# A change to a kernel

A Trainium2 kernel in raw Bass. Each change is traced through the code before it is run; then its result is given, and at the end why.

## The inputs

From the reference program:

~~~python
kernel_name = 'mk_xattn_ffn_d2_seqx_r4_d37f6e'
~~~

The reference program's inputs, by name, type and shape:

~~~text
x: float32 [8, 512, 256]
ctx_1024: float32 [8, 512, 256]
L0_xattn_ig_kernel: float32 [768, 4]
L0_xattn_ig_bias: float32 [4]
L0_xattn_fg_kernel: float32 [768, 4]
L0_xattn_fg_bias: float32 [4]
L0_xattn_outnorm_weight: float32 [4, 64]
L0_ffn_w1: float32 [256, 1024]
L0_ffn_b1: float32 [1024]
L0_ffn_w2: float32 [1024, 256]
L0_ffn_b2: float32 [256]
L1_xattn_W_Query: float32 [256, 1024]
L1_xattn_W_Key: float32 [256, 1024]
L1_xattn_W_Value: float32 [256, 1024]
L1_xattn_W_Output: float32 [1024, 256]
L1_xattn_B_Query: float32 [1024]
L1_xattn_B_Key: float32 [1024]
L1_xattn_B_Value: float32 [1024]
L1_xattn_B_Output: float32 [256]
L1_ffn_gate_w: float32 [8, 256]
L1_ffn_w1: float32 [8, 256, 256]
L1_ffn_w2: float32 [8, 256, 256]
~~~

## The kernel

This version passes the check below. Parts that the changes do not touch are left out, as marked.

~~~python
from contextlib import ExitStack
import concourse.bass as bass
from concourse import mybir
F32 = mybir.dt.float32
BF16 = mybir.dt.bfloat16
I32 = mybir.dt.int32
U32 = mybir.dt.uint32
ALU = mybir.AluOpType
ACT = mybir.ActivationFunctionType
AX = mybir.AxisListType
ds = bass.ds
P = 128
B, S, D = 8, 512, 256
N = B * S
TPB = S // P
NT = N // P
DC = D // P
MH, MD = 4, 64
F = 1024
FC = F // P
# ... lines 21 to 23 left out
CAP = N // E
# ... lines 25 to 30 left out
def sems(ctx, nc, phase, names):
    return {n: ctx.enter_context(nc.semaphore(f"{phase}_{n}")) for n in names.split()}
def wait_apart(eng, sem, value):
    eng.wait_ge(sem, value)
    eng.nop(nofuse=True)
def norm_batch_dve(dve, s, i, x_all, tmp, wait_free):
    for t in range(TPB):
        ins = dve.bn_stats(tmp["stats"][:, t, :], x_all[:, ds(i * TPB + t, 1), :].rearrange("p a d -> p (a d)"))
    ins.then_inc(s["stats"], 1)
    wait_apart(dve, s["stats"], i + 1)
    for t in range(TPB):
        ins = dve.bn_aggr(tmp["mv"][:, t, :], tmp["stats"][:, t, :])
    ins.then_inc(s["mv"], 1)
    dve.wait_ge(s["mv"], i + 1)
    dve.tensor_scalar(tmp["ve"][:, :], tmp["mv"][:, :, 1], LN_EPS, None, ALU.add).then_inc(s["ve"], 1)
    wait_free()
    dve.wait_ge(s["rstd"], i + 1)
    for t in range(TPB):
        ins = dve.tensor_scalar(tmp["xn"][:, t, :], x_all[:, ds(i * TPB + t, 1), :].rearrange("p a d -> p (a d)"),
                                tmp["mv"][:, t, 0:1], tmp["rstd"][:, t:t + 1], ALU.subtract, ALU.mult)
    ins.then_inc(s["xn"], 1)
def norm_batch_pool(pool, s, i, tmp, minus_half):
    wait_apart(pool, s["ve"], i + 1)
    pool.tensor_tensor(tmp["rstd"][:, :], tmp["ve"][:, :], minus_half[:, 0:TPB], ALU.pow).then_inc(s["rstd"], 1)
def norm_tmp(sb, count):
    return [{"stats": sb(f"stats{n}", [P, TPB, 6], F32), "mv": sb(f"mv{n}", [P, TPB, 2], F32),
             "ve": sb(f"ve{n}", [P, TPB], F32), "rstd": sb(f"rstd{n}", [P, TPB], F32),
             "xn": sb(f"xn{n}", [P, TPB, D], F32)} for n in range(count)]
def allocator(ctx, nc, phase):
    def sb(name, shape, dt):
        return ctx.enter_context(nc.sbuf_tensor(f"{phase}_{name}", shape, dt))
    return sb
def setup(nc, c, x, x_all):
    with ExitStack() as ctx:
        s = sems(ctx, nc, "st", "x zero fill")
        with nc.Block() as block:
            @block.sync
            def _(sp):
                xv = x.rearrange("b (t p) d -> p (b t) d", p=P)
                for i in range(B):
                    sp.dma_start(x_all[:, i * TPB:(i + 1) * TPB, :], xv[:, i * TPB:(i + 1) * TPB, :]).then_inc(s["x"], 16)
                sp.wait_ge(s["x"], 16 * B)
# ... lines 73 to 97 left out
def mlstm_gates(nc, c, x_all, xnT_all, ctxT_all, cols, gate_rows, max_rows, ctx_in, ig_kernel, ig_bias, fg_kernel,
# ... lines 99 to 101 left out
    with ExitStack() as ctx:
        sb = allocator(ctx, nc, "mg")
        tmp = norm_tmp(sb, 2)
        ctx_s = sb("ctx", [P, 2, TPB, D], F32)
# ... lines 106 to 111 left out
        ps = ctx.enter_context(nc.psum_tensor("mg_ps", [P, 8, 512], F32))
        XN_BANK, CTX_BANK, GATE_BANK, COL_BANK = 0, 2, 4, 6
        s = sems(ctx, nc, "mg", "w bias wset gw ctx0 ctx1 stats mv ve rstd xn xn_turned ctx_turned xnT ctxT gates own own_stored "
                 "ig_in fg_in rows act_rows cols_ps cols max_stored")
        cv = ctx_in.rearrange("b (t p) d -> b p t d", p=P)
        ident = c["ident"]
        BANKS_FREE = 2
        with nc.Block() as block:
            @block.sync
            def _(sp):
# ... lines 122 to 135 left out
                sp.dma_start(gbias[0:MH, :], ig_bias.rearrange("(h a) -> h a", a=1)).then_inc(s["bias"], 16)
                sp.dma_start(gbias[32:32 + MH, :], fg_bias.rearrange("(h a) -> h a", a=1)).then_inc(s["bias"], 16)
# ... lines 138 to 152 left out
            def _(pool):
                pool.memset(gbias[:, :], 0.0).then_inc(s["wset"], 1)
                with pool.Fori(0, B // 2) as pair:
                    for par in range(2):
                        norm_batch_pool(pool, s, pair * 2 + par, tmp[par], c["minus_half"])
            @block.tensor
            def _(pe):
                def turn(i, par):
                    pe.wait_ge(s["xn"], i + 1)
                    pe.wait_ge(s["xnT"], i)
                    for k in range(DC):
                        for t in range(TPB):
                            ins = pe.transpose(ps[:, XN_BANK + k, P * t:P * t + P],
                                               tmp[par]["xn"][:, t, P * k:P * k + P], ident[:, :])
                    ins.then_inc(s["xn_turned"], 1)
                    pe.wait_ge(s[f"ctx{par}"], 16 * (i // 2 + 1))
                    pe.wait_ge(s["ctxT"], i)
                    for k in range(DC):
                        for t in range(TPB):
                            ins = pe.transpose(ps[:, CTX_BANK + k, P * t:P * t + P], ctx_s[:, par, t, P * k:P * k + P],
                                               ident[:, :])
                    ins.then_inc(s["ctx_turned"], 1)
# ... lines 175 to 201 left out
            def _(act):
                def keep_turned(i):
                    act.wait_ge(s["xn_turned"], i + 1)
                    for k in range(DC):
                        ins = act.copy(xnT_all[:, k, ds(i * S, S)], ps[:, XN_BANK + k, :])
                    ins.then_inc(s["xnT"], 1)
                    act.wait_ge(s["ctx_turned"], i + 1)
                    for k in range(DC):
                        ins = act.copy(ctxT_all[:, k, ds(i * S, S)], ps[:, CTX_BANK + k, :])
                    ins.then_inc(s["ctxT"], 1)
                def keep_gates(i, par):
                    act.wait_ge(s["gates"], i + 1)
                    act.activation(own[:, ds(i, 1), :].rearrange("h a n -> h (a n)"), ps[0:GW, GATE_BANK + par, :],
                                   ACT.Identity, bias=gbias[:, :]).then_inc(s["own"], 1)
                act.wait_ge(s["bias"], 32)
# ... lines 217 to 227 left out
                act.activation(lfg[:, :], efg[:, :], ACT.Ln, bias=1.0).then_inc(s["act_rows"], 1)
# ... lines 229 to 231 left out
            def _(dve):
                dve.sem_inc(s["own"], BANKS_FREE)
# ... lines 234 to 236 left out
                for half in range(2):
# ... lines 238 to 240 left out
                    dve.tensor_tensor(dst[:, DC:2 * DC, :], src[:, DC:2 * DC, :], src[:, 2 * DC:3 * DC, :],
                                      ALU.add).then_inc(s["gw"], 1)
                norm_batch_dve(dve, s, 0, x_all, tmp[0], lambda: None)
                norm_batch_dve(dve, s, 1, x_all, tmp[1], lambda: None)
                with dve.Fori(1, B // 2) as pair:
                    for par in range(2):
                        i = pair * 2 + par
                        norm_batch_dve(dve, s, i, x_all, tmp[par], lambda: dve.wait_ge(s["xn_turned"], i - 1))
# ... lines 249 to 265 left out
def mlstm_mix(nc, c, x_all, xnT_all, ctxT_all, cols, max_rows, ctx_in, outnorm):
    OFF = [0, 512, 896, 1152]
    LEN = [S - P * t for t in range(TPB)]
    PACK = sum(LEN)
    U = MH * B
    with ExitStack() as ctx:
        sb = allocator(ctx, nc, "mm")
# ... lines 273 to 279 left out
        hT = sb("hT", [MD + 1, 2, S], F32)
# ... lines 281 to 284 left out
        ps = ctx.enter_context(nc.psum_tensor("mm_ps", [P, 8, 512], F32))
        M_BANK, C_BANK, H_BANK, TURN_BANK = 0, 2, 5, 7
        s = sems(ctx, nc, "mm", "w ones qkT mrow vaug m_ps d_exp d_masked c_ps c pv hT h_turned hs fin fin_pow out")
# ... lines 288 to 306 left out
        def wait_count(eng, sem, value):
            if not isinstance(value, int) or value > 0:
                eng.wait_ge(sem, value)
        with nc.Block() as block:
            @block.sync
            def _(sp):
                def load(i, par):
                    sp.dma_start(mrow[:, par, :], max_rows[ds(i, 1), :, :].rearrange("a h n -> (a h) n")
                                 ).then_inc(s["mrow"], 16)
                    sp.dma_start(qT[:, par, :, :], xnT_all[:, :, ds(i * S, S)]).then_inc(s["qkT"], 16)
                    sp.dma_start(kT[:, par, :, :], ctxT_all[:, :, ds(i * S, S)]).then_inc(s["qkT"], 16)
                    for t in range(TPB):
                        sp.dma_start(vaug[:, par, t, :, 0:MD], cv[ds(i, 1), :, t, :].rearrange(
                            "a p (h d) -> p (a h) d", h=MH)).then_inc(s["vaug"], 16)
                load(0, 0)
                row = outnorm.rearrange("h d -> (h d)").rearrange("(a n) -> a n", a=1)
                sp.dma_start(w_row[:, :], row.broadcast_to([P, D])).then_inc(s["w"], 16)
                sp.wait_ge(s["pv"], 1)
                load(1, 1)
                with sp.Fori(0, B // 2 - 1) as pair:
                    for par in range(2):
                        i = pair * 2 + par + 2
                        sp.wait_ge(s["pv"], MH * (i - 1) + 1)
                        load(i, par)
            @block.tensor
            def _(pe):
# ... lines 333 to 337 left out
                def turn_head(u, i, par, h):
                    wait_count(pe, s["hs"], u)
                    wait_apart(pe, s["hT"], u + 1)
# ... lines 341 to 344 left out
                def scores(u, i, par, h):
                    pe.wait_ge(s["qkT"], 32 * (i + 1))
                    lo = MD * (h % 2)
                    for t in range(TPB):
                        bank, at = (t, 0) if t < 3 else (2, LEN[2])
# ... lines 350 to 356 left out
                def values(u, i, par, h):
                    pe.wait_ge(s["vaug"], 16 * TPB * (i + 1))
                    wait_count(pe, s["hT"], u - 1)
                    pe.wait_ge(s["c"], u * 3 + 3)
                    for t in range(TPB):
                        ins = pe.matmul(ps[0:MD + 1, H_BANK + h % 2, P * t:S], vaug[:, par, t, h, :],
# ... lines 363 to 374 left out
            def _(act):
                def decay(u, i, par, h):
                    act.wait_ge(s["m_ps"], u + 1)
                    wait_count(act, s["c"], u * 3 - 3)
                    for t in range(TPB):
                        ins = act.activation(Dm[:, h % 2, OFF[t]:OFF[t] + LEN[t]], ps[:, M_BANK + h % 2, P * t:S],
                                             ACT.Exp, scale=-1.0, bias=cols[:, 0, t, ds(u, 1)])
                    ins.then_inc(s["d_exp"], 1)
                def keep_outputs(u, i, par, h):
                    act.wait_ge(s["pv"], u + 1)
                    wait_count(act, s["h_turned"], u - 1)
                    act.copy(hT[:, h % 2, :], ps[0:MD + 1, H_BANK + h % 2, :]).then_inc(s["hT"], 1)
# ... lines 387 to 394 left out
            def _(pool):
# ... lines 396 to 401 left out
                def add_heads(i):
                    wait_apart(pool, s["fin"], 11 * i + 11)
                    pool.tensor_tensor(nrm[:, 7, :], nrm[:, 6, :], c["minus_half"][:, 0:MH * TPB],
# ... lines 405 to 412 left out
                    xv = x_all[:, ds(i * TPB, TPB), :].rearrange("p t (h d) -> p h t d", h=MH)
                    pool.tensor_tensor(xv, xv, hv, ALU.add).then_inc(s["out"], 1)
# ... lines 415 to 425 left out
            def _(dve):
                def weigh(u, i, par, h):
                    dve.wait_ge(s["d_masked"], TPB * (u + 1))
                    wait_count(dve, s["pv"], u - 1)
                    for bank in range(3):
                        dve.wait_ge(s["c_ps"], u * 3 + bank + 1)
                        lo, n = OFF[bank], (LEN[bank] if bank < 2 else LEN[2] + LEN[3])
                        dve.scalar_tensor_tensor(out=C[:, h % 2, lo:lo + n], in0=ps[:, C_BANK + bank, 0:n],
                                                 scalar=MD ** -0.5, in1=Dm[:, h % 2, lo:lo + n],
                                                 op0=ALU.mult, op1=ALU.mult).then_inc(s["c"], 1)
                def keep_head(u, i, par, h):
                    dve.wait_ge(s["h_turned"], u + 1)
                    dve.tensor_copy(hs[:, par, h, :, :], ps[:, TURN_BANK, 0:TPB * (MD + 1)].rearrange(
                        "p (t d) -> p t d", t=TPB)).then_inc(s["hs"], 1)
                def finish_heads(i, par, part):
# ... lines 441 to 443 left out
                    if part == 0:
# ... lines 445 to 450 left out
                        fin(dve.tensor_tensor(n0, n0, cols[:, 1, :, ds(i * MH, MH)].rearrange("p t h -> p h t"),
                                              ALU.max), 2)
                        fin(dve.tensor_scalar(nrm[:, 1, :], nrm[:, 0, :], MIX_EPS, None, ALU.add), 3)
# ... lines 454 to 456 left out
                    elif part == 1:
                        fin(dve.tensor_reduce(nrm[:, 3, :], hw[:, :, :], AX.X, ALU.add), 6)
                        fin(dve.tensor_scalar(nrm[:, 4, :], nrm[:, 3, :], 1.0 / MD, None, ALU.mult), 7)
                        fin(dve.tensor_tensor(hw[:, :, :], hw[:, :, :], wide(4), ALU.subtract), 8)
                    else:
                        fin(dve.tensor_tensor(sq[:, :, :], hw[:, :, :], hw[:, :, :], ALU.mult), 9)
                        fin(dve.tensor_reduce(nrm[:, 5, :], sq[:, :, :], AX.X, ALU.add), 10)
                        fin(dve.tensor_scalar(nrm[:, 6, :], nrm[:, 5, :], 1.0 / MD, MIX_EPS, ALU.mult, ALU.add), 11)
# ... lines 465 to 472 left out
def norm_and_turn(nc, c, phase, x_all, xnT_all, rows=None):
    with ExitStack() as ctx:
        sb = allocator(ctx, nc, phase)
        tmp = norm_tmp(sb, 1)[0]
        ps = ctx.enter_context(nc.psum_tensor(f"{phase}_ps", [P, DC, 512], F32))
        s = sems(ctx, nc, phase, "stats mv ve rstd xn turned out stored")
        FREE_AT_START = "turned stored out".split()
        with nc.Block() as block:
            @block.gpsimd
            def _(pool):
                with pool.Fori(0, B) as i:
                    norm_batch_pool(pool, s, i, tmp, c["minus_half"])
            @block.vector
            def _(dve):
                for name in FREE_AT_START:
                    dve.sem_inc(s[name], 1)
                with dve.Fori(0, B) as i:
                    def wait_free():
                        dve.wait_ge(s["turned"], i + 1)
                        if rows is not None:
                            dve.wait_ge(s["stored"], 16 * i + 1)
                    norm_batch_dve(dve, s, i, x_all, tmp, wait_free)
            @block.tensor
            def _(pe):
                with pe.Fori(0, B) as i:
                    pe.wait_ge(s["xn"], i + 1)
                    pe.wait_ge(s["out"], i + 1)
                    for k in range(DC):
                        for t in range(TPB):
                            ins = pe.transpose(ps[:, k, P * t:P * t + P], tmp["xn"][:, t, P * k:P * k + P],
                                               c["ident"][:, :])
                    ins.then_inc(s["turned"], 1)
            @block.scalar
            def _(act):
                with act.Fori(0, B) as i:
                    act.wait_ge(s["turned"], i + 2)
                    for k in range(DC):
                        ins = act.copy(xnT_all[:, k, ds(i * S, S)], ps[:, k, :])
                    ins.then_inc(s["out"], 1)
            if rows is not None:
                @block.sync
                def _(sp):
                    rv = rows.rearrange("(b t p) d -> b p t d", p=P, t=TPB)
                    with sp.Fori(0, B) as i:
                        sp.wait_ge(s["xn"], i + 1)
                        sp.dma_start(rv[ds(i, 1), :, :, 0:D].rearrange("a p t d -> p (a t) d"),
                                     tmp["xn"][:, :, :]).then_inc(s["stored"], 16)
                    sp.wait_ge(s["stored"], 16 * B + 1)
# ... lines 521 to 534 stand in the diff
                sp.dma_start(w1_s[:, :, :], w1.rearrange("(c p) f -> p c f", p=P)).then_inc(s["w"], 16)
# ... lines 536 to 582 stand in the diff
    F32R = mybir.dt.float32r
    with ExitStack() as ctx:
        sb = allocator(ctx, nc, "at")
        w_next = sb("w_next", [P, 3, DC, P], F32)
        b_next = sb("b_next", [P, 3], F32)
        w_s = sb("w", [P, 3, DC, P], F32)
        b_s = sb("b", [P, 3], F32)
        wo_s = sb("wo", [P, HP, D], F32)
        bo_s = sb("bo", [P, D], F32)
        q2 = sb("q2", [P, 2, 2, S], F32R)
        k_own = sb("k_own", [P, 2, S], F32R)
        k2 = sb("k2", [P, 2, 2, 2, S], F32R)
        vT = sb("vT", [P, S], F32)
        V = sb("V", [P, 2, TPB, P], F32)
        Pr = sb("Pr", [P, 4, S], F32)
        PT = sb("PT", [P, 2, 2, TPB, S], F32)
        oT = sb("oT", [P, S], F32)
        nmax = sb("nmax", [P, 4], F32)
        rsum = sb("rsum", [P, 4], F32)
        rinv = sb("rinv", [P, 4], F32)
        ps = ctx.enter_context(nc.psum_tensor("at_ps", [P, 8, 512], F32))
        S_BANK, T_BANK, A_BANK, O_BANK, Y_BANK = 0, 2, 4, 6, 7
        s = sems(ctx, nc, "at", "w wo bo scaled q_ps qh ql k_ps kh kl k2 v_ps vT vturned V s_ps nmax exp rinv pn t_ps "
                 "pt_v pt_a pv oT y_ps x bo_add")
        w_dram = [W.rearrange("(c p) n -> p c n", p=P) for W in (Wq, Wk, Wv)]
# ... lines 608 to 613 left out
        def every_unit(eng, body, begin_pair=None):
            body(0, 0, first=True)
            with eng.Fori(0, HP - 1) as hp:
                if begin_pair:
                    begin_pair(hp)
                with eng.Fori(0, B // 2 - 1) as pair:
# ... lines 620 to 623 left out
            with eng.Fori(0, B // 2 - 1) as pair:
                body(pair * 2 + (U - B + 1), 1)
                body(pair * 2 + (U - B + 2), 0)
            body(U - 1, 1, last=True)
            body(U, 0, drain=True)
        def wait_turned_copies(eng, u, n):
            eng.wait_ge(s["pt_v"], u * BY_DVE[NBL] + BY_DVE[n])
            if BY_ACT[n]:
                eng.wait_ge(s["pt_a"], u * BY_ACT[NBL] + BY_ACT[n])
        with nc.Block() as block:
            @block.sync
            def _(sp):
                def load_qkv(hp):
                    for k in range(3):
                        sp.dma_start(w_next[:, k, :, :], w_dram[k][:, :, ds(hp * P, P)]).then_inc(s["w"], 16)
                        sp.dma_start(b_next[:, k:k + 1], b_dram[k][:, ds(hp, 1)], allow_slow_non_contiguous=True
# ... lines 640 to 649 left out
                sp.dma_start(bo_s[:, :], Bo.rearrange("(a d) -> a d", a=1).broadcast_to([P, D])).then_inc(s["bo"], 16)
                double_keys(0, 0)
                def body(u, par, first=False, last=False, switch=None, drain=False):
                    if drain or last:
# ... lines 654 to 660 left out
            def _(pe):
                def project(u, k):
                    src = xnT_all if k == 0 else ctxT_all
# ... lines 664 to 671 left out
                    for d in range(DC):
                        ins = pe.matmul(ps[:, A_BANK + k % 2, :], w_s[:, k, d, :], src[:, d, ds(b * S, S)],
                                        start=d == 0, stop=d == DC - 1)
                    ins.then_inc(s[("q_ps", "k_ps", "v_ps")[k]], 1)
                def turn_values(u):
                    pe.wait_ge(s["vT"], u + 1)
                    pe.wait_ge(s["kl"], u + 1)
                    for t in range(TPB):
                        ins = pe.transpose(ps[:, A_BANK + 1, P * t:P * t + P], vT[:, P * t:P * t + P], c["ident"][:, :])
                    ins.then_inc(s["vturned"], 1)
                def score(u, par, j, first):
                    if j >= 2 or not first:
# ... lines 684 to 692 left out
                def turn(u, j, first=False):
                    pe.wait_ge(s["pn"], NBL * u + j + 1)
                    if j >= 2:
                        wait_turned_copies(pe, u, j - 1)
                    elif not first:
                        wait_turned_copies(pe, u - 1, NBL - 1 + j)
                    for t in range(TPB):
                        ins = pe.transpose(ps[:, T_BANK + j % 2, P * t:P * t + P], Pr[:, j % 4, P * t:P * t + P],
                                           c["ident"][:, :])
                    ins.then_inc(s["t_ps"], 1)
# ... lines 703 to 712 left out
                def output(u, half):
# ... lines 714 to 716 left out
                    for t in (2 * half, 2 * half + 1):
                        ins = pe.matmul(ps[:, Y_BANK - half, D * (t % 2):D * (t % 2) + D], oT[:, P * t:P * t + P],
                                        wo_s[:, ds(u // B, 1), :].rearrange("p a d -> p (a d)"), start=True, stop=True)
                    ins.then_inc(s["y_ps"], 1)
                def body(u, par, first=False, last=False, switch=None, drain=False):
                    for j in range(NBL):
                        if not drain:
                            score(u, par, j, first)
                        if j >= 2 and not drain:
                            turn(u, j - 2, first)
                        if j < 2 and not first:
                            turn(u - 1, NBL - 2 + j)
                        if j < 3 and not last and not drain:
                            project(u + 1, j)
                        if j in (3, 4) and not first:
                            weigh_values(u - 1, 1 - par, j - 3)
                        if j == 5 and not last and not drain:
                            turn_values(u + 1)
                        if j in (6, 7) and not first:
# ... lines 736 to 741 left out
            def _(act):
                def queries(u, par):
                    act.wait_ge(s["q_ps"], u + 1)
                    for h in range(2):
                        own = slice(AD * h, AD * h + AD)
                        ins = act.activation(q2[own, par, h, :], ps[own, A_BANK, :], ACT.Identity, bias=b_s[own, 0:1])
# ... lines 748 to 754 left out
                def values(u):
                    act.wait_ge(s["v_ps"], u + 1)
                    act.wait_ge(s["vturned"], u)
                    act.activation(vT[:, :], ps[:, A_BANK, :], ACT.Identity, bias=b_s[:, 2:3]).then_inc(s["vT"], 1)
                def body(u, par, first=False, last=False, switch=None, drain=False):
                    ahead = not last and not drain
                    for j in range(NBL):
                        if not drain:
# ... lines 763 to 765 left out
                            act.activation(Pr[:, j % 4, :], ps[:, S_BANK + j % 2, :], ACT.Exp,
                                           bias=nmax[:, j % 4:j % 4 + 1], accum_out=rsum[:, j % 4:j % 4 + 1]
# ... lines 768 to 774 left out
                        if j == 5 and not first:
                            act.wait_ge(s["pv"], u)
                            act.copy(oT[:, :], ps[:, O_BANK, :]).then_inc(s["oT"], 1)
# ... lines 778 to 789 left out
            def _(pool):
                def body(u, par, first=False, last=False, switch=None, drain=False):
                    if drain:
                        return
                    for j in range(NBL):
                        wait_apart(pool, s["rinv"], NBL * u + j + 1)
                        pool.tensor_scalar(Pr[:, j % 4, :], Pr[:, j % 4, :], rinv[:, j % 4:j % 4 + 1], 1.0,
                                           ALU.mult, ALU.mult).then_inc(s["pn"], 1)
                every_unit(pool, body)
            @block.vector
            def _(dve):
# ... lines 801 to 808 left out
                def keys(u):
                    dve.wait_ge(s["kh"], u + 1)
                    dve.scalar_tensor_tensor(out=k_own[:, 1, :], in0=ps[:, A_BANK + 1, :], scalar=b_s[:, 1:2],
                                             in1=k_own[:, 0, :], op0=ALU.add, op1=ALU.subtract).then_inc(s["kl"], 1)
# ... lines 813 to 830 left out
                def add_out(u, half):
                    dve.wait_ge(s["y_ps"], 2 * u + half + 1)
                    xv = x_all[:, ds((u % B) * TPB + 2 * half, 2), :].rearrange("p t d -> p (t d)")
                    dve.tensor_tensor(xv, ps[:, Y_BANK - half, :], xv, ALU.add).then_inc(s["x"], 1)
# ... lines 835 to 840 left out
                def body(u, par, first=False, last=False, switch=None, drain=False):
                    ahead = not last and not drain
# ... lines 843 to 874 left out
                with dve.Fori(0, NT) as t:
                    xv = x_all[:, ds(t, 1), :].rearrange("p a d -> p (a d)")
                    dve.tensor_tensor(xv, xv, bo_s[:, :], ALU.add).then_inc(s["bo_add"], 1)
def router(nc, c, xnT_all, gate_w, rows, prob, final, idx_get, idx_put, valid):
    with ExitStack() as ctx:
        sb = allocator(ctx, nc, "ro")
# ... lines 881 to 887 left out
        before = sb("before", [P, NT, E], F32)
# ... lines 889 to 897 left out
        step = sb("step", [P, E], F32)
# ... lines 899 to 911 left out
        ps = ctx.enter_context(nc.psum_tensor("ro_ps", [P, 4, 512], F32))
        s = sems(ctx, nc, "ro", "gw gT_ps gT l_ps lT lt_ps lg v ones_mm pre_mm prob exp slot_ps built")
# ... lines 914 to 921 left out
        FREE_AT_START = "lT lg".split()
        with nc.Block() as block:
            @block.sync
            def _(sp):
                sp.dma_start(gw[:, :], gate_w).then_inc(s["gw"], 16)
                sp.wait_ge(s["prob"], 1)
                with nc.allow_non_contiguous_dma("8 probabilities per row"):
                    sp.dma_start(rows.rearrange("(t p) d -> p t d", p=P)[:, :, D:ROW], prob[:, :, :]).then_inc(s["gw"], 16)
                sp.wait_ge(s["gw"], 32)
            @block.scalar
            def _(act):
                act.wait_ge(s["v"], 2)
                act.activation(flat(lg), flat(lg), ACT.Exp).then_inc(s["exp"], 1)
# ... lines 935 to 969 left out
            def _(dve):
                for name in FREE_AT_START:
                    dve.sem_inc(s[name], 1)
# ... lines 973 to 1079 left out
def experts(nc, c, rows, ysum, w1, w2, idx_get, idx_put, valid):
    EC = EF // P
    with ExitStack() as ctx:
        sb = allocator(ctx, nc, "ex")
# ... lines 1084 to 1091 left out
        hT = sb("hT", [P, EC, CAP], F32)
        y = sb("y", [P, 2, CT, D], F32)
        ps = ctx.enter_context(nc.psum_tensor("ex_ps", [P, 8, 512], F32))
        W_BANK, X_BANK, H_BANK, Y_BANK = 0, 2, 4, 6
        s = sems(ctx, nc, "ex", "w0 w1 ix ix_put got0 got1 w_ps wT x_ps xT sc h_ps hT y_ps y put landed")
# ... lines 1097 to 1106 left out
        with nc.Block() as block:
            @block.sync
            def _(sp):
                def load(e, par):
                    sp.dma_start(w1_in[:, par, :, :], w1[ds(e, 1)].rearrange("a (c p) d -> p (a c) d", p=P)
                                 ).then_inc(s[f"w{par}"], 16)
                    sp.dma_start(w2_in[:, par, :, :], w2[ds(e, 1)].rearrange("a (c p) f -> p (a c) f", p=P)
                                 ).then_inc(s[f"w{par}"], 16)
                load(0, 0)
                load(1, 1)
                with sp.Fori(1, E // 2) as pair:
                    for par in range(2):
                        e = pair * 2 + par
                        sp.wait_ge(s["w_ps"], 2 * (e - 1))
                        load(e, par)
            @block.gpsimd
            def _(pool):
# ... lines 1124 to 1135 left out
                def step(e, par):
                    if not is_last(e):
                        gather(e + 1, 1 - par)
                    if not is_first(e):
                        wait_apart(pool, s["put"], 16 * CT * e)
                    pool.sem_inc(s["landed"], 1)
                    pool.tensor_copy(ix[:, par, 1, :], idx_put[:, ds(e, 1), :].rearrange("p a t -> p (a t)")
                                     ).then_inc(s["ix_put"], 1)
                    wait_apart(pool, s["ix_put"], e + 1)
                    wait_apart(pool, s["y"], e + 1)
                    for t in range(CT):
                        pool.indirect_dma_start(
                            out=ysum, out_offset=bass.IndirectOffsetOnAxis(ap=ix[:, par, 1, t:t + 1], axis=0),
                            in_=y[:, par, t, :], in_offset=None, compute_op=ALU.add).then_inc(s["put"], 16)
                gather(0, 0)
                every_expert(pool, step)
                pool.wait_ge(s["put"], 16 * CT * E)
            @block.tensor
            def _(pe):
                def turn_weights(e, par):
# ... lines 1156 to 1158 left out
                    for k in range(DC):
                        for f in range(EC):
                            ins = pe.transpose(ps[:, W_BANK, (k * EC + f) * P:(k * EC + f + 1) * P],
                                               w1_in[:, par, f, P * k:P * k + P], c["ident"][:, :])
                    ins.then_inc(s["w_ps"], 1)
                    for f in range(EC):
                        for k in range(DC):
                            ins = pe.transpose(ps[:, W_BANK + 1, (f * DC + k) * P:(f * DC + k + 1) * P],
                                               w2_in[:, par, k, P * f:P * f + P], c["ident"][:, :])
                    ins.then_inc(s["w_ps"], 1)
                def turn_tokens(e, par):
# ... lines 1170 to 1172 left out
                    for k in range(DC):
                        for t in range(CT):
                            ins = pe.transpose(ps[:, X_BANK + k, P * t:P * t + P], xg[:, par, t, P * k:P * k + P],
                                               c["ident"][:, :])
                    ins.then_inc(s["x_ps"], 1)
                def step(e, par):
                    pe.wait_ge(s["wT"], 2 * e + 2)
                    pe.wait_ge(s["xT"], e + 1)
                    for f in range(EC):
                        for k in range(DC):
                            ins = pe.matmul(ps[:, H_BANK + f, :], w1T[:, par, k, P * f:P * f + P], xT[:, par, k, :],
# ... lines 1184 to 1187 left out
                    pe.wait_ge(s["hT"], EC * (e + 1))
                    if not is_first(e):
                        pe.wait_ge(s["y"], e)
                    for t in range(CT):
                        for f in range(EC):
                            ins = pe.matmul(ps[:, Y_BANK + t // 2, D * (t % 2):D * (t % 2) + D],
                                            hT[:, f, P * t:P * t + P], w2T[:, par, f, :], start=f == 0,
                                            stop=f == EC - 1)
                    ins.then_inc(s["y_ps"], 1)
# ... lines 1197 to 1200 left out
                every_expert(pe, step)
            @block.scalar
            def _(act):
                def keep_tokens(e, par):
                    act.wait_ge(s["x_ps"], e + 1)
                    for k in range(DC):
                        ins = act.copy(xT[:, par, k, :], ps[:, X_BANK + k, :])
                    ins.then_inc(s["xT"], 1)
                def step(e, par):
                    if not is_first(e):
                        act.wait_ge(s["y_ps"], e)
                    for f in range(EC):
                        act.wait_ge(s["h_ps"], EC * e + f + 1)
                        act.activation(hT[:, f, :], ps[:, H_BANK + f, :], ACT.Gelu).then_inc(s["hT"], 1)
                    if not is_last(e):
                        keep_tokens(e + 1, 1 - par)
                keep_tokens(0, 0)
                every_expert(act, step)
            @block.vector
            def _(dve):
# ... lines 1221 to 1227 left out
                def step(e, par):
                    if not is_last(e):
                        keep_weights(e + 1, 1 - par)
                    if not is_first(e):
                        dve.wait_ge(s["y"], e)
                    dve.wait_ge(s[f"got{par}"], 16 * CT * (e // 2 + 1))
                    dve.tensor_tensor(sc[:, :], xg[:, par, :, ds(e + D, 1)].rearrange("p t a -> p (t a)"),
                                      valid[:, ds(e, 1), :].rearrange("p a t -> p (a t)"), ALU.mult
                                      ).then_inc(s["sc"], 1)
                    dve.wait_ge(s["sc"], e + 1)
                    dve.wait_ge(s["y_ps"], e + 1)
                    if not is_first(e):
                        dve.wait_ge(s["landed"], e)
                    for t in range(CT):
                        ins = dve.tensor_scalar(y[:, par, t, :],
                                                ps[:, Y_BANK + t // 2, D * (t % 2):D * (t % 2) + D],
                                                sc[:, t:t + 1], None, ALU.mult)
                    ins.then_inc(s["y"], 1)
                keep_weights(0, 0)
                every_expert(dve, step)
def clear_sum(nc, ysum):
    with ExitStack() as ctx:
        z = ctx.enter_context(nc.sbuf_tensor("cl_z", [P, D], F32))
        s = sems(ctx, nc, "cl", "z out")
# ... lines 1252 to 1254 left out
            def _(dve):
                dve.memset(z[:, :], 0.0).then_inc(s["z"], 1)
            @block.sync
            def _(sp):
                sp.wait_ge(s["z"], 1)
                yv = ysum.rearrange("(t p) d -> t p d", p=P)
                for t in range(R):
                    sp.dma_start(yv[t], z[:, :]).then_inc(s["out"], 16)
                sp.wait_ge(s["out"], 16 * R)
def finish(nc, x_all, ysum, out):
    with ExitStack() as ctx:
        y = ctx.enter_context(nc.sbuf_tensor("fi_y", [P, 2, TPB, D], F32))
        s = sems(ctx, nc, "fi", "y0 y1 sum out")
        yv = ysum[0:N, :].rearrange("(t p) d -> p t d", p=P)
        ov = out.rearrange("b (t p) d -> p (b t) d", p=P)
        with nc.Block() as block:
            @block.sync
            def _(sp):
                for i in range(B):
                    if i >= 2:
                        sp.wait_ge(s["sum"], i - 1)
                    sp.dma_start(y[:, i % 2, :, :], yv[:, i * TPB:(i + 1) * TPB, :]).then_inc(s[f"y{i % 2}"], 16)
            @block.vector
            def _(dve):
                for i in range(B):
                    dve.wait_ge(s[f"y{i % 2}"], 16 * (i // 2 + 1))
                    xv = x_all[:, i * TPB:(i + 1) * TPB, :]
                    dve.tensor_tensor(xv, xv, y[:, i % 2, :, :], ALU.add).then_inc(s["sum"], 1)
            @block.scalar
            def _(act):
                for i in range(B):
                    act.wait_ge(s["sum"], i + 1)
                    act.dma_start(ov[:, i * TPB:(i + 1) * TPB, :], x_all[:, i * TPB:(i + 1) * TPB, :]).then_inc(s["out"], 16)
                act.wait_ge(s["out"], 16 * B)
def build(nc, a, rows, ysum, gate_rows, max_rows, out):
    with ExitStack() as ctx:
        sb = allocator(ctx, nc, "k")
        x_all = sb("x", [P, NT, D], F32)
        c = {"ident": sb("ident", [P, P], F32), "sel": sb("sel", [MH, MH, P], F32), "lower": sb("lower", [P, P], F32),
             "lower_bf": sb("lower_bf", [P, P], BF16), "ones_row": sb("ones_row", [P, S], F32),
             "ones_bf": sb("ones_bf", [P, P], BF16), "minus_half": sb("minus_half", [P, 16], F32),
             "earlier": sb("earlier", [P, E, E], F32), "slot": sb("slot", [P, P], F32), "part": sb("part", [P, 1], F32),
             "tile_no": sb("tile_no", [P, NT], F32), "spare": sb("spare", [P, 1], F32)}
        setup(nc, c, a["x"], x_all)
        with nc.Block() as block:
            @block.vector
            def _(dve):
                dve.tensor_copy(c["lower_bf"][:, :], c["lower"][:, :])
        with ExitStack() as mid:
            sbm = allocator(mid, nc, "m")
            ctxT_all = sbm("ctxT", [P, DC, N], F32)
            xnT_all = sbm("xnT", [P, DC, N], F32)
            with ExitStack() as mix:
                cols = allocator(mix, nc, "mx")("cols", [P, 2, TPB, MH * B], F32)
                mlstm_gates(nc, c, x_all, xnT_all, ctxT_all, cols, gate_rows, max_rows, a["ctx_1024"],
                            a["L0_xattn_ig_kernel"], a["L0_xattn_ig_bias"], a["L0_xattn_fg_kernel"],
# ... lines 1311 to 1319 stand in the diff
        clear_sum(nc, ysum)
        prob = sb("prob", [P, NT, E], F32)
        final = sb("final", [P, NT, E], F32)
        idx_get = sb("idx_get", [P, E, CT], I32)
        idx_put = sb("idx_put", [P, E, CT], I32)
        valid = sb("valid", [P, E, CT], F32)
        with ExitStack() as mid:
            xnT_all = allocator(mid, nc, "r")("xnT", [P, DC, N], F32)
            norm_and_turn(nc, c, "n3", x_all, xnT_all, rows)
            router(nc, c, xnT_all, a["L1_ffn_gate_w"], rows, prob, final, idx_get, idx_put, valid)
        experts(nc, c, rows, ysum, a["L1_ffn_w1"], a["L1_ffn_w2"], idx_get, idx_put, valid)
        finish(nc, x_all, ysum, out)
_INS = ["x", "ctx_1024", "L0_xattn_ig_kernel", "L0_xattn_ig_bias", "L0_xattn_fg_kernel", "L0_xattn_fg_bias",
        "L0_xattn_outnorm_weight", "L0_ffn_w1", "L0_ffn_b1", "L0_ffn_w2", "L0_ffn_b2", "L1_xattn_W_Query",
        "L1_xattn_W_Key", "L1_xattn_W_Value", "L1_xattn_W_Output", "L1_xattn_B_Query", "L1_xattn_B_Key",
        "L1_xattn_B_Value", "L1_xattn_B_Output", "L1_ffn_gate_w", "L1_ffn_w1", "L1_ffn_w2"]
def kernel(**inputs):
    import numpy as np
    import concourse.bacc as bacc
    from concourse.bass_utils import run_bass_kernel_spmd as run
    nc = bacc.Bacc("TRN2", target_bir_lowering=False, num_devices=1)
    arrays, aps = {}, {}
    for name in _INS:
        arr = np.ascontiguousarray(inputs[name])
        arrays[f"in_{name}"] = arr
        aps[name] = nc.dram_tensor(f"in_{name}", arr.shape, mybir.dt.from_np(arr.dtype), kind="ExternalInput").ap()
    rows = nc.dram_tensor("rows", (N, ROW), F32, kind="Internal").ap()
    ysum = nc.dram_tensor("ysum", (N + SPARE, D), F32, kind="Internal").ap()
    out = nc.dram_tensor("out_0", (B, S, D), F32, kind="ExternalOutput").ap()
    gate_rows = nc.dram_tensor("gate_rows", (2, B, MH, S), F32, kind="Internal").ap()
    max_rows = nc.dram_tensor("max_rows", (B, MH, S), F32, kind="Internal").ap()
# ... lines 1351 to 1353 left out
~~~

## The check

Each version is built for the chip and then run in the instruction-level simulator with its race detector on. The run must end, and the outputs must be finite and agree with the reference within bounds. A version can fail by a data race, a semaphore race, a deadlock, NaN or inf, wrong values, a read of memory that it has not written, or a refusal by the build. The simulator fills memory that was never written with NaN and refuses most reads of bytes that still belong to an earlier tile.

## Change 1, to the kernel above

~~~diff
--- before.py
+++ after.py
@@ -521,14 +521,23 @@
 def mlp(nc, c, x_all, xnT_all, w1, b1, w2, b2):
     with ExitStack() as ctx:
         sb = allocator(ctx, nc, "mlp")
+        tmp_in, tmp_out = norm_tmp(sb, 2)
         w1_s = sb("w1", [P, DC, F], F32)
         w2_s = sb("w2", [P, FC, D], F32)
         b1_s = sb("b1", [P, FC], F32)
         b2_s = sb("b2", [P, D], F32)
         hT = sb("hT", [P, FC, S], F32)
         ps = ctx.enter_context(nc.psum_tensor("mlp_ps", [P, 8, 512], F32))
+        H_BANK, Y_BANK, TURN_BANK = 0, 4, 6
         s = sems(ctx, nc, "mlp", "w h_ps hT y_ps y b")
-        FREE_AT_START = "y y_ps".split()
+        s_in = sems(ctx, nc, "mli", "stats mv ve rstd xn turned out")
+        s_out = sems(ctx, nc, "mlo", "stats mv ve rstd xn turned out")
+        FREE_AT_START = [s["y"], s["y_ps"], s_in["turned"], s_out["turned"], s_out["out"]]
+        def every_row(eng, step):
+            step(0, first=True)
+            with eng.Fori(1, B - 1) as i:
+                step(i)
+            step(B - 1, last=True)
         with nc.Block() as block:
             @block.sync
             def _(sp):
@@ -536,47 +545,96 @@
                 sp.dma_start(w2_s[:, :, :], w2.rearrange("(c p) d -> p c d", p=P)).then_inc(s["w"], 16)
                 sp.dma_start(b1_s[:, :], b1.rearrange("(c p) -> p c", p=P), allow_slow_non_contiguous=True).then_inc(s["w"], 16)
                 sp.dma_start(b2_s[:, :], b2.rearrange("(a d) -> a d", a=1).broadcast_to([P, D])).then_inc(s["w"], 16)
+            @block.gpsimd
+            def _(pool):
+                def step(i, first=False, last=False):
+                    if not last:
+                        norm_batch_pool(pool, s_in, i + 1, tmp_in, c["minus_half"])
+                    norm_batch_pool(pool, s_out, i, tmp_out, c["minus_half"])
+                norm_batch_pool(pool, s_in, 0, tmp_in, c["minus_half"])
+                every_row(pool, step)
             @block.tensor
             def _(pe):
-                pe.wait_ge(s["w"], 64)
-                with pe.Fori(0, B) as i:
+                def turn(sn, i, tmp):
+                    pe.wait_ge(sn["xn"], i + 1)
+                    for k in range(DC):
+                        for t in range(TPB):
+                            ins = pe.transpose(ps[:, TURN_BANK + k, P * t:P * t + P], tmp["xn"][:, t, P * k:P * k + P],
+                                               c["ident"][:, :])
+                    ins.then_inc(sn["turned"], 1)
+                def step(i, first=False, last=False):
+                    pe.wait_ge(s_in["out"], i + 1)
                     for f in range(FC):
                         if f >= 4:
                             pe.wait_ge(s["hT"], FC * i + f - 3)
                         for k in range(DC):
-                            ins = pe.matmul(ps[:, f % 4, :], w1_s[:, k, P * f:P * f + P], xnT_all[:, k, ds(i * S, S)],
-                                            start=k == 0, stop=k == DC - 1)
+                            ins = pe.matmul(ps[:, H_BANK + f % 4, :], w1_s[:, k, P * f:P * f + P],
+                                            xnT_all[:, k, ds(i * S, S)], start=k == 0, stop=k == DC - 1)
                         ins.then_inc(s["h_ps"], 1)
+                    if not last:
+                        pe.wait_ge(s_out["out"], i + (1 if first else 0))
+                        turn(s_in, i + 1, tmp_in)
                     pe.wait_ge(s["y"], TPB * i + 1)
                     pe.wait_ge(s["hT"], FC * i + FC)
                     for t in range(TPB):
                         for f in range(FC):
-                            ins = pe.matmul(ps[:, 4 + t, 0:D], hT[:, f, P * t:P * t + P], w2_s[:, f, :],
-                                            start=f == 0, stop=f == FC - 1)
+                            ins = pe.matmul(ps[:, Y_BANK + t // 2, D * (t % 2):D * (t % 2) + D],
+                                            hT[:, f, P * t:P * t + P], w2_s[:, f, :], start=f == 0, stop=f == FC - 1)
                         ins.then_inc(s["y_ps"], 1)
+                    if not first:
+                        if not last:
+                            pe.wait_ge(s_in["out"], i + 2)
+                        turn(s_out, i - 1, tmp_out)
+                turn(s_in, 0, tmp_in)
+                pe.wait_ge(s["w"], 64)
+                every_row(pe, step)
+                pe.wait_ge(s_out["out"], B)
+                turn(s_out, B - 1, tmp_out)
             @block.scalar
             def _(act):
-                act.wait_ge(s["w"], 64)
-                with act.Fori(0, B) as i:
+                def keep_turned(sn, i):
+                    act.wait_ge(sn["turned"], i + 2)
+                    for k in range(DC):
+                        ins = act.copy(xnT_all[:, k, ds(i * S, S)], ps[:, TURN_BANK + k, :])
+                    ins.then_inc(sn["out"], 1)
+                def step(i, first=False, last=False):
                     act.wait_ge(s["y_ps"], TPB * i + 1)
                     for f in range(FC):
                         act.wait_ge(s["h_ps"], FC * i + f + 1)
-                        act.activation(hT[:, f, :], ps[:, f % 4, :], ACT.Gelu, bias=b1_s[:, f:f + 1]).then_inc(s["hT"], 1)
+                        act.activation(hT[:, f, :], ps[:, H_BANK + f % 4, :], ACT.Gelu, bias=b1_s[:, f:f + 1]
+                                       ).then_inc(s["hT"], 1)
+                    if not last:
+                        keep_turned(s_in, i + 1)
+                    if not first:
+                        keep_turned(s_out, i - 1)
+                keep_turned(s_in, 0)
+                act.wait_ge(s["w"], 64)
+                every_row(act, step)
+                keep_turned(s_out, B - 1)
             @block.vector
             def _(dve):
-                for name in FREE_AT_START:
-                    dve.sem_inc(s[name], 1)
-                dve.wait_ge(s["w"], 64)
-                with dve.Fori(0, B) as i:
+                for sem in FREE_AT_START:
+                    dve.sem_inc(sem, 1)
+                def norm(sn, i, tmp):
+                    norm_batch_dve(dve, sn, i, x_all, tmp, lambda: dve.wait_ge(sn["turned"], i + 1))
+                def step(i, first=False, last=False):
+                    if not last:
+                        norm(s_in, i + 1, tmp_in)
                     for t in range(TPB):
                         dve.wait_ge(s["y_ps"], TPB * i + t + 2)
                         xv = x_all[:, ds(i * TPB + t, 1), :].rearrange("p a d -> p (a d)")
-                        dve.tensor_tensor(xv, ps[:, 4 + t, 0:D], xv, ALU.add).then_inc(s["y"], 1)
+                        dve.tensor_tensor(xv, ps[:, Y_BANK + t // 2, D * (t % 2):D * (t % 2) + D], xv, ALU.add
+                                          ).then_inc(s["y"], 1)
                     dve.wait_ge(s["y"], TPB * i + TPB + 1)
                     for t in range(TPB):
                         xv = x_all[:, ds(i * TPB + t, 1), :].rearrange("p a d -> p (a d)")
                         ins = dve.tensor_tensor(xv, xv, b2_s[:, :], ALU.add)
                     ins.then_inc(s["b"], 1)
+                    wait_apart(dve, s["b"], i + 1)
+                    norm(s_out, i, tmp_out)
+                norm(s_in, 0, tmp_in)
+                dve.wait_ge(s["w"], 64)
+                every_row(dve, step)
 def attention(nc, c, x_all, xnT_all, ctxT_all, Wq, Wk, Wv, Wo, Bq, Bk, Bv, Bo):
     U = HP * B
     NBL = 2 * TPB
@@ -1311,9 +1369,7 @@
                             a["L0_xattn_fg_bias"])
                 mlstm_mix(nc, c, x_all, xnT_all, ctxT_all, cols, max_rows, a["ctx_1024"],
                           a["L0_xattn_outnorm_weight"])
-            norm_and_turn(nc, c, "n1", x_all, xnT_all)
             mlp(nc, c, x_all, xnT_all, a["L0_ffn_w1"], a["L0_ffn_b1"], a["L0_ffn_w2"], a["L0_ffn_b2"])
-            norm_and_turn(nc, c, "n2", x_all, xnT_all)
             attention(nc, c, x_all, xnT_all, ctxT_all, a["L1_xattn_W_Query"], a["L1_xattn_W_Key"],
                       a["L1_xattn_W_Value"], a["L1_xattn_W_Output"], a["L1_xattn_B_Query"], a["L1_xattn_B_Key"],
                       a["L1_xattn_B_Value"], a["L1_xattn_B_Output"])
~~~

### Trace

1. Hunks in order.
   - Allocation: adds `tmp_in, tmp_out` (two `norm_tmp` sets), the constants `H_BANK, Y_BANK, TURN_BANK = 0, 4, 6`, semaphore sets `s_in` and `s_out`, five semaphores raised at the start, and `every_row` (trip 0, a loop over 1..6, trip 7).
   - Pool: a new block for both norms' powers.
   - PE: `turn` into banks 6 and 7; the second matmul's output moves from `ps[:, 4 + t, 0:D]` to `ps[:, Y_BANK + t // 2, D * (t % 2):...]`, so four banks become two.
   - ACT: `keep_turned` copies banks 6 and 7 to `xnT_all`.
   - DVE: norms for row i+1 (in) and row i (out), and the add reads the repacked Y banks.
   - `build`: both `norm_and_turn` calls ("n1", "n2") go.

2. Space and names. Each norm set holds `xn` of 4*256*4 = 4096 B plus under 200 B, so about 8.4 KiB is added. The phase's own tensors (8 + 8 + 1 + 16 KiB) beside `x_all`, `xnT_all` and `ctxT_all` (32 KiB each) remain far below 208 KiB. `stats0`/`stats1` and the prefixes `mli`/`mlo` keep names distinct. PSUM is 8 banks as before: 0-3, 4-5, 6-7.

3. Does `xnT_all` have a writer before its first read, with "n1" removed? PE trip 0 begins with `pe.wait_ge(s_in["out"], i + 1)`, that is 1. `s_in["out"]` starts at 0 and only `keep_turned(s_in, 0)` raises it, after `turned >= 2`. That value is 1 from DVE plus 1 from `turn(s_in, 0)`. The bytes are present. For attention, `keep_turned(s_out, 7)` waits for turned >= 9 = 1 + 8 turns, so all eight blocks are rewritten.

4. Is block i-1 of `xnT_all` overwritten while the first matmul still reads it? `keep_turned(s_out, i - 1)` runs on ACT in trip i after `h_ps >= 8*i + 8`, and PE matmuls complete in program order, so trip i-1's reads are over. Block i+1 had no earlier reader in this phase.

5. Turn banks 6/7, trip by trip.
   - Trip 0: `turn(s_in, 1)` follows `s_in["out"] >= 1` (the copy of turn 0) and `s_out["out"] >= 1`, met by the starting increment.
   - Trip 3: the last user is `turn(s_out, 1)` of trip 2. Its copy brings `s_out["out"]` to 1 + 2 = 3, and the wait is for i = 3. Then `turn(s_out, 2)` waits for `s_in["out"] >= 5`, the copy of turn 4.
   - Trip 7 has no such wait before `turn(s_out, 6)`. Can the copy of `turn(s_out, 5)` still be reading? That copy is the tail of ACT trip 6. PE trip 7 waits `hT >= 64`, raised by ACT activations of trip 7, which stand behind the copy in ACT's queue; the Trainium skill's PSUM page calls ScalarE's queue strict FIFO. The copies are therefore ahead.
   - After the loop: `s_out["out"] >= 8` is reached by the copy of turn 6 (1 + 7 = 8).

6. Deadlock. Pool order is in 0, (in 1, out 0), ..., out 7; DVE's is the same. DVE trip i: `norm(s_in, i+1)` waits for turned >= i+2, which is `turn(s_in, i)`, issued in PE trip i-1 (or before the trips for i = 0). PE trip i's `turn(s_in, i+1)` needs that norm, which DVE does before waiting on `y_ps`. `norm(s_out, i)` needs turned >= i+1, i.e. `turn(s_out, i-1)` at the end of PE trip i, which needs DVE's trip i-1 and ACT's `keep_turned(s_in, i+1)`, both earlier. ACT trip i ends on that same turn. No cycle appears.

7. Norm data. `norm(s_out, i)` reads the row after `wait_apart(dve, s["b"], i + 1)`; `b` rises once per trip on the last in-order add. `norm(s_in, i+1)` reads a row that DVE has not yet changed. `tmp["xn"]` is rewritten after the matching turn. Pool touches SBUF only. The start increments precede, on DVE, the `xn` increments that let PE raise `turned`, so their order is fixed.

8. Repacked Y banks. PE's lines are `for t in range(TPB): for f in range(FC): ins = pe.matmul(ps[:, Y_BANK + t // 2, ...])`, and `ins.then_inc(s["y_ps"], 1)` stands inside the `t` loop. With the start value 1, trip 0 gives y_ps = 2 after t = 0 (bank 4, columns 0-255), 3 after t = 1 (bank 4, columns 256-511), 4 after t = 2 (bank 5, columns 0-255), 5 after t = 3.
   DVE waits `y_ps >= TPB * i + t + 2`, for t = 0 the value 2, and then reads bank 4, columns 0-255, through `dve.tensor_tensor(xv, ps[:, Y_BANK + t // 2, ...], xv, ALU.add)`.
   Does anything hold PE's t = 1 group back until that read ends? Its waits, `y >= TPB*i + 1` and `hT >= 8*i + 8`, both stand before the t loop. PE proceeds at once to eight matmuls into columns 256-511 of bank 4, all 128 partitions, while DVE reads that bank. The same recurs at t = 2/3 in bank 5, and in trips 3 and 7 alike.

9. Do disjoint columns excuse it? The skill's PSUM page says a TensorE write and a VectorE read of one bank and quadrant at once collide even at disjoint columns, and that guarding must go by bank. Before the change t had banks 4, 5, 6, 7, one each, so the per-t increment was safe. The bytes themselves do not overlap, and `start` at t = 1 clears bits only, not t = 0's finished data. The fault is therefore the bank conflict, not the sums. `experts` packs the same way but raises `y_ps` only after its whole t loop, so that code does not show this pattern to be ordered.

10. Weighing. The handshakes on the turn banks, `xnT_all` and the norm scratch close. The two Y banks do not: DVE's read of t = 0 and PE's write of t = 1 have no ordering in either direction, in every trip, and DVE is released exactly when that write begins. The forecast is an unordered PSUM bank access reported in the first row.

Verdict before the run: it fails with a data race (chance of passing: 7 in 100).

### Result

The version failed with a data race.

~~~text
PsumBankConflict: PSUM bank conflict (core 0): DVE READ(mlp_ps) and the earlier PE WRITE(mlp_ps) both use PSUM bank 4, partitions 0-31, and nothing orders them: the earlier instruction is PE instruction #632 and engine DVE is only synchronized with PE instructions through #624.
Prior Instruction I-2516 :  PE Matmult out=[dt.float32@mlp_ps_set+2304:[[4096, 128], [1, 256]]] in=[dt.float32@mlp_w2_set+1792:[[2048, 128], [1, 256]], dt.float32@mlp_hT_set+3712:[[4096, 128], [1, 128]]] start_tensor_calc=False stop_tensor_calc=True tile_size=(128, 128) tile_position=(0, 0)  update:S[mlp_y_ps]++1
Current Instruction I-2897 : DVE TensorTensor wait:S[mlp_y_ps]>=2 out=[dt.float32@k_x_set:[[8192, 128], [1, 256]]] in=[dt.float32@mlp_ps_set+2048:[[4096, 128], [1, 256]], dt.float32@k_x_set:[[8192, 128], [1, 256]]] op=AluOpType.add  update:S[mlp_y]++1
~~~

## Trying a fix

Step 8 found this: #624 ends PE's t = 0 group, which releases DVE at `mlp_y_ps` >= 2, and #632 ends t = 1 at offset 2304, bank 4 like DVE's read at 2048. DVE must await each bank's second group: counts 3 and 5.

~~~diff
--- before.py
+++ after.py
@@ -622,5 +622,5 @@
                         norm(s_in, i + 1, tmp_in)
                     for t in range(TPB):
-                        dve.wait_ge(s["y_ps"], TPB * i + t + 2)
+                        dve.wait_ge(s["y_ps"], TPB * i + t // 2 * 2 + 3)
                         xv = x_all[:, ds(i * TPB + t, 1), :].rearrange("p a d -> p (a d)")
                         dve.tensor_tensor(xv, ps[:, Y_BANK + t // 2, D * (t % 2):D * (t % 2) + D], xv, ALU.add
~~~

In trip i, DVE reads bank 4 only after 4*i + 3 and bank 5 only after 4*i + 5, so both groups of the bank are done; PE returns to bank 4 only after `y` >= 4*i + 5. The t loop on PE waits for no DVE add, so no cycle arises, and all increments keep their number. The remaining risk is a second fault in the turn banks or norm semaphores that the first one hid; recounting them finds none. Chance of passing: 92 in 100.

The patched version passed the check.

The run confirms that waiting for each bank's second group removes the conflict and that no second fault was hidden behind it in the simulator; the patched version was not run on a chip. The patch cures the fault. It gives up only the overlap of a bank's first add with that bank's second group, which was the fault itself; adds on bank 4 may still overlap matmuls into bank 5.

## Why change 1 failed

PSUM access by two engines has to be ordered by bank and quadrant, not by address. The rule comes from the message and the Trainium skill's PSUM page. Before the change, `ps[:, 4 + t, 0:D]` gave each t its own bank, which protected the same per-t increment. By that page a chip is harmed too if the two overlap, with `PSUM_COLLISION`, status 1004 and mostly wrong reads (not run).

The trace in hindsight. The forecast before the failing run was right. Step 8 decided it, and step 9 supplied the bank rule and the contrast with `experts`. The message settles the question in step 9 whether disjoint columns excuse the pair: they do not. The failing run stopped at this pair in trip 0, so it did not test the closures of steps 5 to 7 for the later trips; the patched version keeps those handshakes and passed the check.

To carry over. When matmul outputs are repacked so that several share one PSUM bank and quadrant, recheck each completion increment and the waits on it: a reader on another engine, released after the first part, needs the writer held off that bank and quadrant until the read ends, or its release moved to the last part written there.
